# A change to a kernel

A Trainium2 kernel in raw Bass. Each change is traced through the code before it is run; then its result is given, and at the end why.

## The inputs

The reference program's inputs, by name, type and shape:

~~~text
x: float32 [4, 256, 128]
ctx_1024: float32 [4, 1601, 128]
fside_BxSxS2_0: float32 [4, 256, 1601]
mask_Bx1x1xS2_ff0: float32 [4, 1, 1, 1601]
L0_attn_Wqkv: float32 [384, 128]
L0_attn_Wo: float32 [128, 128]
L0_xattn_Wq: float32 [4, 128, 16, 64]
L0_xattn_Wk: float32 [4, 128, 16, 64]
L0_xattn_Wv: float32 [4, 128, 16, 64]
L0_xattn_Wo: float32 [4, 16, 64, 128]
L0_xattn_Wth: float32 [4, 1, 32]
L0_xattn_bth: float32 [4, 32]
L0_xattn_Wto: float32 [4, 32, 1]
L0_xattn_bto: float32 [4, 1]
L0_xattn_Wf1: float32 [4, 128, 512]
L0_xattn_bf1: float32 [4, 512]
L0_xattn_Wf2: float32 [4, 512, 128]
L0_xattn_bf2: float32 [4, 128]
L0_ffn_Wg: float32 [8, 128]
L0_ffn_W1: float32 [8, 256, 128]
L0_ffn_W2: float32 [8, 128, 256]
L0_ffn_W3: float32 [8, 256, 128]
~~~

## The kernel

This version passes the check below. Parts that the changes do not touch are left out, as marked.

~~~python
from contextlib import ExitStack
import concourse.bass as bass
from concourse import mybir
F32 = mybir.dt.float32
ALU = mybir.AluOpType
ACT = mybir.ActivationFunctionType
P = 128
B, S, D, T = 4, 256, 128, 1601
FT = S // P
L, HEADS, HD, HID = 4, 16, 64, 32
STEPS = L * B
PAIRS = HEADS // 2
UNITS = HEADS * FT
TT = -(-T // P)
LAST = T - (TT - 1) * P
TG = 4
CUT = 1024
FILT, FB = 512, 4
SH, SHD, GH = 16, 8, 4
SG = SH // GH
E, EH, CAP = 8, 256, 128
# ... lines 22 to 55 stand in the diff
    return p, parity
# ... lines 57 to 62 stand in the diff
            return ctx.enter_context(nc.sbuf_tensor(name, shape, F32))
        def sem(name):
            return ctx.enter_context(nc.semaphore(name))
        psum = ctx.enter_context(nc.psum_tensor("banks", [P, 8, 512], F32))
        ident = sb("ident", [P, P])
        half = sb("half", [P, 8])
        coef = sb("coef", [P, 2, (STEPS + 1) * HID])
        negc = sb("negc", [P, (STEPS + 1) * HID])
        nbto = sb("nbto", [P, STEPS + 1])
        xs = sb("xs", [P, STEPS + B, FT, D])
        dist = sb("dist", [P, 2, FT, T])
        maskb = sb("maskb", [P, T])
        nmask = sb("nmask", [P, T])
        relu = sb("relu", [P, 2, FT, T])
        nb_next = sb("nb_next", [P, FT, T])
        nb_cur = sb("nb_cur", [P, FT, T])
# ... lines 79 to 87 stand in the diff
        bf2 = sb("bf2", [P, D])
        xcur = sb("xcur", [P, FT, D])
        xn = sb("xn", [P, FT, D])
        xnT = sb("xnT", [P, S])
        q_sb = sb("q_sb", [P, 2, S])
        qk_sb = sb("qk_sb", [P, 2, 2, S])
        nmA = sb("nmA", [P, 4])
# ... lines 95 to 102 stand in the diff
        vv = sb("vv", [P, TILES])
        sd = sb("sd", [P, TILES])
        rs = sb("rs", [P, TILES])
        def sems(*names):
            return [sem(n) for n in names]
# ... lines 108 to 115 stand in the diff
                         "std_ready", "x_written", "xn_done")
        (scores, scored, exped, turned, turn_copied, on_done, rinv_done, mm, mm_copied,
         relu_done, term_done) = sems("scores", "scored", "exped", "turned", "turn_copied",
                                      "on_done", "rinv_done", "mm", "mm_copied", "relu_done", "term_done")
        (sa_qkv, sa_rope, sa_turned, sa_qkT, sa_qm, sa_scores, sa_scored, sa_exp, sa_pT, sa_pTc,
         sa_pv, sa_on, sa_oT, sa_oTc, sa_y) = sems(
            "sa_qkv", "sa_rope", "sa_turned", "sa_qkT", "sa_qm", "sa_scores", "sa_scored", "sa_exp", "sa_pT",
            "sa_pTc", "sa_pv", "sa_on", "sa_oT", "sa_oTc", "sa_y")
        (mo_x, mo_xT, mo_xTc, mo_sc, mo_scc, mo_max, mo_e, mo_w, mo_wT, mo_wTc, mo_h, mo_sil, mo_g, mo_y,
         mo_acc, out_ready) = sems(
            "mo_x", "mo_xT", "mo_xTc", "mo_sc", "mo_scc", "mo_max", "mo_e", "mo_w", "mo_wT", "mo_wTc", "mo_h",
            "mo_sil", "mo_g", "mo_y", "mo_acc", "out_ready")
        sa_x = sb("sa_x", [P, FT, D])
        sa_xT = sb("sa_xT", [P, S])
        cos = sb("cos", [P, FT, 2 * D])
        sin = sb("sin", [P, FT, 2 * D])
        wqkvT = sb("wqkvT", [P, 3 * D])
        woT = sb("woT", [P, D])
# ... lines 134 to 140 stand in the diff
        v_sa = flatT[:, 1536:1792].rearrange("p (a b) -> p a b", a=2)
        qkT = flatT[:, 1792:2304].rearrange("p (a b) -> p a b", a=2)
        o_sa = flatT[:, 2304:2560].rearrange("p (a b) -> p a b", a=2)
        oT_sa = flatT[:, 2560:2816]
        qm = flatV[:, 0:1024].rearrange("p (a b) -> p a b", a=GH)
# ... lines 146 to 151 left out
        flatR = relu[:, :, :, :].rearrange("p a b c -> p (a b c)")
# ... lines 153 to 156 left out
        x2 = flatD[:, 0:1024].rearrange("p (a b) -> p a b", a=TILES)
        acc = flatD[:, 1024:2048].rearrange("p (a b) -> p a b", a=TILES)
# ... lines 159 to 174 left out
        def tiles_of(g):
            return range(4 * g, min(4 * g + 4, TT))
        def rows_of(t):
            return P if t < TT - 1 else LAST
# ... lines 179 to 182 left out
        def _(sp):
            sp.sem_inc(scored, 2)
            sp.sem_inc(turned, 2 * TG)
            sp.sem_inc(turn_copied, 2)
            sp.sem_inc(on_done, 4)
            sp.sem_inc(mm_copied, 2)
            sp.sem_inc(term_done, 2)
# ... lines 190 to 194 left out
            sp.dma_start(maskb[:], d["mask"][0].to_broadcast([P, T])).then_inc(mask_ld, 16)
            sp.dma_start(dist[:, 0], f_tiles[0]).then_inc(dist_ld, 16)
            sp.wait_ge(nmask_done, 1)
            sp.dma_start(maskb[:], d["mask"][1].to_broadcast([P, T])).then_inc(mask_ld, 16)
            with sp.Fori(0, B) as b:
                sp.dma_start(sa_xT[:], d["xT"][b]).then_inc(xT_ld, 16)
                sp.dma_start(sa_x[:], x_tiles[b]).then_inc(x_ld, 16)
                sp.wait_ge(x_written, b + 1)
                apart(sp)
# ... lines 204 to 236 stand in the diff
                sp.dma_start(wexp[:, e], d["wexp"][e]).then_inc(exp_ld[e], 16)
            for e in range(2, E):
                sp.wait_ge(mo_y, 2 * (e - 1))
                sp.dma_start(wexp[:, e % 2], d["wexp"][e]).then_inc(exp_ld[e % 2], 16)
            sp.wait_ge(out_ready, 1)
            sp.dma_start(d["out"].rearrange("b (t p) d -> p (b t) d", p=P), yout).then_inc(out_st, 16)
            sp.wait_ge(out_st, 16)
        @block.gpsimd
        def _(pool):
            nc.gpsimd.memset(half[:], 0.5).then_inc(half_set, 1)
            pool.wait_ge(half_set, 1)
            def root(n, width):
# ... lines 249 to 258 stand in the diff
            def turn(out, in_, k=P):
                return nc.tensor.transpose(out, in_, ident[0:k, 0:k])
            pe.wait_ge(const_ld, 16 * 7)
            with pe.Fori(0, B) as b:
                pe.wait_ge(xT_ld, 16 * (b + 1))
                for ft in range(FT):
                    mat(psum[:, 6 + ft, 0:3 * D], sa_xT[:, ft * P:(ft + 1) * P], wqkvT[:], start=True, stop=True
                        ).then_inc(sa_qkv, 1)
                pe.wait_ge(sa_rope, b + 1)
                for a in range(2):
                    for ft in range(FT):
                        last = turn(psum[:, 6, (2 * a + ft) * P:(2 * a + ft + 1) * P], qkr[:, ft, a * D:(a + 1) * D])
                last.then_inc(sa_turned, 1)
                with pe.Fori(0, SG) as g:
                    group = b * SG + g
                    for h in range(GH):
                        pe.wait_ge(sa_qm, GH * group + h + 1)
                        mat(psum[:, h, 0:P], qm[:, h, 0:P], qkT[:, 1, 0:P], start=True, stop=True)
                        mat(psum[:, h, P:3 * P], qm[:, h, P:2 * P], qkT[:, 1, :], start=True, stop=True
                            ).then_inc(sa_scores, 1)
                    for h in range(GH):
# ... lines 280 to 282 left out
                        for c in range(3):
                            last = turn(psum[:, 4 + h % 2, c * P:(c + 1) * P], s_sa[:, h, c * P:(c + 1) * P])
                        last.then_inc(sa_pT, 1)
                    pe.wait_ge(sa_pTc, GH * group + GH)
                    for h in range(GH):
                        vs = [v_sa[:, ft, bass.ds(g * (GH * SHD) + h * SHD, SHD)] for ft in range(FT)]
                        o = [psum[:, 7, (a * GH + h) * SHD:(a * GH + h + 1) * SHD] for a in range(2)]
                        mat(o[0], pT_sa[:, h, 0:P], vs[0], start=True, stop=True)
                        mat(o[1], pT_sa[:, h, P:2 * P], vs[0], start=True, stop=False)
                        last = mat(o[1], pT_sa[:, h, 2 * P:3 * P], vs[1], start=False, stop=True)
                    last.then_inc(sa_pv, 1)
                pe.wait_ge(sa_on, (b + 1) * SG)
                for ft in range(FT):
                    last = turn(psum[:, 6, ft * P:(ft + 1) * P], o_sa[:, ft, :])
                last.then_inc(sa_oT, 1)
                pe.wait_ge(sa_oTc, b + 1)
                for ft in range(FT):
                    last = mat(psum[:, 7, ft * P:(ft + 1) * P], oT_sa[:, ft * P:(ft + 1) * P], woT[:],
# ... lines 301 to 342 stand in the diff
                                   start=True, stop=True)
                else:
                    for ft in range(FT):
                        for f in range(FB):
                            last = mat(ps[:, ft * P:(ft + 1) * P], hT[:, f, ft * P:(ft + 1) * P], wf2[:, f, :],
                                       start=(f == 0), stop=(f == FB - 1))
# ... lines 349 to 356 stand in the diff
                        z = min(a + 512, hi)
                        last = mat(psum[:, 2 * c + i, 0:z - a],
                                   qk_sb[:, parity, k // 2, (k % 2) * P:(k % 2 + 1) * P], ctxT[:, a:z],
                                   start=True, stop=True)
                    last.then_inc(scores, 1)
            def unit_turn(s, u, k, groups):
                n = s * UNITS + u
                for g in groups:
                    if g == 0:
                        pe.wait_ge(exped, n + 1)
                    pe.wait_ge(turn_copied, TG * n + g + 1)
                    for i, t in enumerate(tiles_of(g)):
# ... lines 369 to 415 stand in the diff
            last.then_inc(mo_xT, 1)
            pe.wait_ge(mo_xTc, 1)
            pe.wait_ge(gate_ld, 16)
            for c in range(2):
                last = mat(psum[0:E, 2 + c, :], wgT, x2T[:, c * 512:(c + 1) * 512], start=True, stop=True)
            last.then_inc(mo_sc, 1)
            for e in range(E):
# ... lines 423 to 425 left out
                for hh in range(2):
                    for c in range(2):
# ... lines 428 to 430 left out
                        for a in range(2):
                            last = mat(psum[:, 2 * (i % 2) + a, :],
# ... lines 433 to 452 left out
        def _(act):
            fun = nc.scalar.activation
            def bias_relu(n, buf, slot, first):
                act.wait_ge(term_done, n + 1)
# ... lines 457 to 460 left out
            with act.Fori(0, B * SG) as group:
# ... lines 462 to 470 left out
                for h in range(GH):
                    act.wait_ge(sa_pT, GH * group + h + 1)
                    fun(pT_sa[:, h, :], psum[:, 4 + h % 2, 0:3 * P], ACT.Copy).then_inc(sa_pTc, 1)
            def unit_exp(s, u, k):
                n = s * UNITS + u
# ... lines 476 to 478 left out
            def unit_copy(s, u, k, groups):
                n = s * UNITS + u
                for g in groups:
                    act.wait_ge(turned, TG * (n + 2) + g + 1)
                    if g == 0:
                        act.wait_ge(on_done, n + 3)
                    ts = tiles_of(g)
                    m = rows_of(ts[-1])
# ... lines 487 to 493 stand in the diff
                    bias_relu((s + 1) * HID + u, k % 2, dist[:, (s + 1) % 2], False)
                    if go:
                        unit_copy(s, u - 1, (k - 1) % 4, (0, 1))
                    unit_exp(s, u, k)
                    if go:
                        unit_copy(s, u - 1, (k - 1) % 4, (2, 3))
            with act.Fori(0, STEPS) as s:
                act.wait_ge(dist_ld, 16 * (s + 2))
                pairs_of(s, pair, act.Fori)
                unit_copy(s, UNITS - 1, 3, range(TG))
            act.wait_ge(mo_max, 1)
            fun(ex8, sc8, ACT.Exp, bias=sm8[:, 0:1]).then_inc(mo_e, 1)
            for i in range(4 * E):
# ... lines 507 to 509 left out
                fun(sil[:, i % 2, 0:512], psum[:, 2 * (i % 2), :], ACT.Silu).then_inc(mo_sil, 1)
        @block.vector
        def _(dve):
            v = nc.vector
            chain = {"base": 0, "n": 0}
            def link(ins):
                chain["n"] += 1
                ins.then_inc(dve_chain, 1)
                dve.wait_ge(dve_chain, chain["base"] + chain["n"])
            def norm(n, src, width, before, after, out, done):
                for t in range(width):
                    last = v.bn_stats(bn[:, t, :], src(t))
                link(last)
                apart(dve)
                for t in range(width):
                    last = v.bn_aggr(mv[:, t, :], bn[:, t, :])
                link(last)
                v.tensor_scalar(vv[:, 0:width], mv[:, 0:width, 1], before, None, ALU.add).then_inc(var_ready, 1)
                dve.wait_ge(std_ready, n + 1)
                link(v.tensor_scalar(rs[:, 0:width], sd[:, 0:width], after, None, ALU.add))
                link(v.reciprocal(rs[:, 0:width], rs[:, 0:width]))
# ... lines 531 to 543 stand in the diff
                    last.then_inc(term_done, 1)
            v.memset(q_sb[:], 0.0)
            dve.wait_ge(coef_ld, 16 * 4)
            v.tensor_scalar(negc[:], negc[:], -1.0, None, ALU.mult)
            link(v.tensor_scalar(nbto[:], nbto[:], -1.0, None, ALU.mult))
            dve.wait_ge(mask_ld, 16)
            v.tensor_scalar(nmask[:], maskb[:], -1.0, nbto[:, 0:1], ALU.mult, ALU.add).then_inc(nmask_done, 1)
            dve.wait_ge(nmask_done, 1)
            for ft in range(FT):
                last = v.tensor_copy(nb_next[:, ft, :], nmask[:])
            link(last)
            dve.wait_ge(const_ld, 16 * 7)
            setup = chain["n"]
            with dve.Fori(0, B) as b:
                chain["base"], chain["n"] = setup + b * CHAIN_SA, 0
                dve.wait_ge(sa_qkv, FT * (b + 1))
                for ft in range(FT):
                    ps = psum[:, 6 + ft, 0:2 * D]
# ... lines 562 to 567 left out
                v.tensor_tensor(qkr, rot1, rot2, ALU.add).then_inc(sa_rope, 1)
# ... lines 569 to 571 left out
                with dve.Fori(0, SG) as g:
# ... lines 573 to 576 left out
                    for h in range(GH):
                        dve.wait_ge(sa_scores, GH * group + h + 1)
                        for a, (lo, hi) in enumerate(((0, P), (P, 3 * P))):
                            apart(dve)
                            v.tensor_tensor_reduce(out=s_sa[:, h, lo:hi], in0=psum[:, h, lo:hi],
                                                   in1=cmask[:, lo:hi], scale=1.0, scalar=BIG, op0=ALU.add,
                                                   op1=ALU.min, accum_out=nm_sa[:, a, h:h + 1]).then_inc(sa_scored, 1)
                    for i in range(2):
                        bias_term(2 * group + i, i, False)
# ... lines 586 to 588 left out
                    v.tensor_tensor(o_sa[:, :, bass.ds(g * GH * SHD, GH * SHD)].rearrange("p a (h c) -> p a h c", c=SHD),
                                    psum[:, 7, 0:2 * GH * SHD].rearrange("p (a h c) -> p a h c", a=2, c=SHD),
                                    ri_sa[:].rearrange("p a (h o) -> p a h o", o=1).to_broadcast([P, 2, GH, SHD]),
                                    ALU.mult).then_inc(sa_on, 1)
                dve.wait_ge(sa_oT, b + 1)
                v.tensor_copy(oT_sa, psum[:, 6, 0:S]).then_inc(sa_oTc, 1)
                dve.wait_ge(sa_y, b + 1)
                dve.wait_ge(x_ld, 16 * (b + 1))
                link(v.tensor_tensor(xcur[:], sa_x[:], psum[:, 7, 0:S].rearrange("p (a c) -> p a c", a=2), ALU.add))
                norm(b, lambda t: xcur[:, t, :], FT, 1e-5, 0.0, lambda t: xs[:, b, t, :], x_written)
                chain_sa = chain["n"]
# ... lines 600 to 606 stand in the diff
                elif kind in ("Q", "Q0"):
                    for h in range(2):
                        k = slice(h * HD, (h + 1) * HD)
# ... lines 610 to 624 stand in the diff
                        last = v.tensor_scalar(hT[:, f, :], ps[:, i * S:(i + 1) * S], bf1[:, f:f + 1], 0.0,
                                               ALU.add, ALU.max)
                last.then_inc(mm_copied, 1)
            def unit_add(s, u, k):
                n = s * UNITS + u
                dve.wait_ge(turned, TG * (n + 1))
                for c, (lo, hi) in enumerate(((0, CUT), (CUT, T))):
                    dve.wait_ge(scores, 2 * n + c + 1)
# ... lines 633 to 635 left out
                    v.tensor_tensor_reduce(
                        out=prob[:, k % 2, lo:hi],
                        in0=psum[:, 2 * c:2 * c + 2, :].rearrange("p a b -> p (a b)")[:, 0:hi - lo],
                        in1=nb_cur[:, k % 2, lo:hi], scale=1.0, scalar=BIG if c == 0 else nmA[:, k:k + 1],
# ... lines 640 to 688 stand in the diff
                    if name == "Y2":
                        dve.wait_ge(mm, n + 1)
                        v.tensor_tensor(xs[:, s + B], xcur[:],
                                        psum[:, bank, 0:S].rearrange("p (a c) -> p a c", a=2), ALU.add
# ... lines 693 to 705 stand in the diff
            norm(first, lambda t: xs[:, STEPS + t // FT, t % FT, :], TILES, 0.0, 1e-6, lambda t: x2[:, t, :], mo_n)
            dve.wait_ge(mo_n, 1)
            link(v.tensor_tensor(acc.rearrange("p t d -> p (t d)"), x2.rearrange("p t d -> p (t d)"),
                                 xs[:, 0:B].rearrange("p b t d -> p (b t d)"), ALU.add))
            norm(first + 1, lambda t: acc[:, t, :], TILES, 1e-5, 0.0, lambda t: x2[:, t, :], mo_x)
# ... lines 711 to 713 left out
            v.tensor_copy(x2T, psum[:, 0:2, :].rearrange("p a b -> p (a b)")).then_inc(mo_xTc, 1)
            dve.wait_ge(mo_sc, 1)
            v.tensor_copy(sc8, psum[0:E, 2:4, :].rearrange("p a b -> p (a b)"))
            link(v.tensor_copy(work, psum[0:E, 2:4, :].rearrange("p a b -> p (a b)")))
            for r in range(CAP // 8):
                link(v.max(top8[:], work))
                if r == 0:
                    v.tensor_scalar(sm8[:, 0:1], top8[:, 0:1], -1.0, None, ALU.mult).then_inc(mo_max, 1)
# ... lines 722 to 728 left out
            v.tensor_scalar(w8, w8, sm8[:, 2:3], None, ALU.mult).then_inc(mo_w, 1)
            def gate(i):
# ... lines 731 to 734 left out
                v.tensor_tensor(gat[:, hh, c * 512:(c + 1) * 512], sil[:, i % 2, 0:512],
                                psum[:, 2 * (i % 2) + 1, :], ALU.mult).then_inc(mo_g, 1)
            for e in range(E):
# ... lines 738 to 744 left out
                for c in range(2):
                    dve.wait_ge(mo_y, 2 * e + c + 1)
                    for i in range(4):
                        t = 4 * c + i
                        last = v.scalar_tensor_tensor(out=acc[:, t, :], in0=psum[:, 4 + c, i * P:(i + 1) * P],
                                                      scalar=wT[:, t, e:e + 1], in1=acc[:, t, :],
                                                      op0=ALU.mult, op1=ALU.add)
                    last.then_inc(mo_acc, 1)
            dve.wait_ge(mo_acc, 2 * E)
            norm(first + 2, lambda t: acc[:, t, :], TILES, 1e-5, 0.0, lambda t: yout[:, t, :], out_ready)
def kernel(**inputs):
    import numpy as np
    import concourse.bacc as bacc
    from concourse.bass_utils import run_bass_kernel_spmd as run
    def f(name):
# ... lines 760 to 768 stand in the diff
    pos = np.arange(S, dtype=np.float32)
    freq = np.exp(-np.float32(np.log(10000.0)) * np.arange(0, SHD, 2, dtype=np.float32) / np.float32(SHD))
    angle = np.repeat(pos[:, None] * freq[None, :].astype(np.float32), 2, axis=1)
    sign = np.tile(np.array([-1.0, 1.0], np.float32), SHD // 2)
    wide = lambda a: np.tile(a.astype(np.float32), (1, 2 * SH)).reshape(FT, P, 2 * D).transpose(1, 0, 2)
    upper = np.where(np.arange(P)[None, :] > np.arange(P)[:, None], 1e30, 0.0).astype(np.float32)
    cmask = np.concatenate([upper, np.zeros((P, P), np.float32), upper], axis=1)
# ... lines 776 to 784 stand in the diff
        "bto": f("L0_xattn_bto").reshape(L)[steps].reshape(1, -1),
        "wf1": f("L0_xattn_Wf1"), "wf2": f("L0_xattn_Wf2").reshape(L, FB, P, D).transpose(0, 2, 1, 3),
        "bf1": f("L0_xattn_bf1").reshape(L, FB, P).transpose(0, 2, 1), "bf2": f("L0_xattn_bf2").reshape(L, 1, D),
        "wgT": f("L0_ffn_Wg").T,
        "wexp": np.concatenate([W1.transpose(0, 2, 1), W3.transpose(0, 2, 1), W2T], axis=2),
        "ident": np.eye(P, dtype=np.float32), "hmask": hmask.astype(np.float32), "cmask": cmask,
        "cos": wide(np.cos(angle)), "sin": wide(np.sin(angle) * sign),
    }
    arrays = {n: np.ascontiguousarray(a) for n, a in arrays.items()}
    nc = bacc.Bacc("TRN2", target_bir_lowering=False, num_devices=1)
    d = {n: nc.dram_tensor("in_" + n, a.shape, F32, kind="ExternalInput").ap() for n, a in arrays.items()}
    d["out"] = nc.dram_tensor("out", (B, S, D), F32, kind="ExternalOutput").ap()
    build(nc, d)
    return run(nc, [{"in_" + n: a for n, a in arrays.items()}], core_ids=[0]).results[0]["out"]
~~~

## The check

Each version is built for the chip and then run in the instruction-level simulator with its race detector on. The run must end, and the outputs must be finite and agree with the reference within bounds. A version can fail by a data race, a semaphore race, a deadlock, NaN or inf, wrong values, a read of memory that it has not written, or a refusal by the build. The simulator fills memory that was never written with NaN and refuses most reads of bytes that still belong to an earlier tile. The race detector takes semaphore waits and drains, with what follows from them, as order. Queue order serves between TensorE's matmuls and transposes, except in the row-tile case below; on another engine it does not order a compute instruction's write after an earlier compute instruction's read, whatever the distance. It also counts as data races, when nothing orders them, two engines on one PSUM bank and 32-partition quadrant, reads included; two matmuls from different row tiles of one tiling mode into one bank and quadrant; and two Pool instructions in which different Q7 cores both read or both write the same 16 partitions, the cores being counted from each operand's start partition. A wait on an engine's compute instruction covers its earlier compute instructions. Most reads of SBUF or PSUM bytes last written under another tensor's name are refused, padding included.

## Change 1, to the kernel above

~~~diff
--- before.py
+++ after.py
@@ -22,34 +22,34 @@
 TOK = B * S
 TILES = TOK // P
 BIG = 3.0e38
-START = ["XN1", "Q0", "QK0", "V0", "V1", "V2"]
-FIRST = [(None, "V3", "Q"), (None, "QK0", "V0"), ("PV", "V1", None), ("PV", "V2", None)]
-MIDDLE = [("PV", "V3", "Q"), ("PV", "QK", "V0"), ("PV", "OT", "V1"), ("PV", "Y", "V2")]
-FINAL = [("PV", "V3", None), ("PV", None, None), ("PV", "OT", None), ("PV", "Y", None)]
-TAIL = ["PV", "PV", "OT", "Y0", "XN2", "H0", "H1", "Y2"]
+START = ["XN1", "Q0", "QK0"]
+FIRST = [(None, "VO0", "Q"), (None, "QK0", None), ("PV", None, None), ("PV", None, None)]
+MIDDLE = [("PV", "VO", "Q"), ("PV", "QK", None), ("PV", "OT", None), ("PV", "Y", None)]
+FINAL = [("PV", "VO", None), ("PV", "XN1", None), ("PV", "OT", "Q"), ("PV", "Y", "QK")]
+TAIL = ["PV", "PV", "OT0", "Y0", "XN2", "H0", "H1", "Y2"]
 def flat(kind):
     return [name for slot in kind for name in slot if name]
-BASE_FIRST = len(START)
 PER_PAIR = len(flat(MIDDLE))
-BASE_MIDDLE = BASE_FIRST + len(flat(FIRST)) - PER_PAIR
+BASE_MIDDLE = len(flat(FIRST)) - PER_PAIR
 BASE_TAIL = BASE_MIDDLE + PER_PAIR * (PAIRS - 1) + len(flat(FINAL))
 TASKS = BASE_TAIL + len(TAIL)
-assert BASE_FIRST % 2 == BASE_MIDDLE % 2 == PER_PAIR % 2 == 0
 NORMS = 2
 CHAIN_SA = 3 + 4
 CHAIN_STEP = 2 * 4 + 1
 QK_AT = flat(MIDDLE).index("QK")
 def pairs_of(s, emit, each_j):
-    emit(s, 0, 0, FIRST, BASE_FIRST, 2)
-    emit(s, 1, 1, MIDDLE, BASE_MIDDLE + PER_PAIR, BASE_FIRST + flat(FIRST).index("QK0"))
+    def middle(p, half, kind, qk_task=None):
+        emit(s, p, half, kind, BASE_MIDDLE + PER_PAIR * p, (BASE_MIDDLE + PER_PAIR * half) % 2,
+             BASE_MIDDLE + PER_PAIR * (p - 1) + QK_AT if qk_task is None else qk_task)
+    emit(s, 0, 0, FIRST, 0, 0, None)
+    middle(1, 1, MIDDLE, flat(FIRST).index("QK0"))
     with each_j(1, PAIRS // 2 - 1) as j:
         for half in range(2):
-            p = 2 * j + half
-            emit(s, p, half, MIDDLE, BASE_MIDDLE + PER_PAIR * p, BASE_MIDDLE + PER_PAIR * (p - 1) + QK_AT)
-    for p, kind in ((PAIRS - 2, MIDDLE), (PAIRS - 1, FINAL)):
-        emit(s, p, p % 2, kind, BASE_MIDDLE + PER_PAIR * p, BASE_MIDDLE + PER_PAIR * (p - 1) + QK_AT)
+            middle(2 * j + half, half, MIDDLE)
+    middle(PAIRS - 2, 0, MIDDLE)
+    middle(PAIRS - 1, 1, FINAL)
 def pair_of(name, p, parity):
-    if name in ("Q", "QK", "QK0", "V0", "V1", "V2"):
+    if name in ("Q", "QK", "QK0"):
         return p + 1, 1 - parity
     if name in ("OT", "Y"):
         return p - 1, 1 - parity
@@ -57,6 +57,8 @@
 def weights_row(s, p):
     step, pair = (s, p) if p < PAIRS else (s + 1, p - PAIRS)
     return (step // B * PAIRS + pair) % (L * PAIRS)
+def task_number(s, local):
+    return len(START) + s * TASKS + local
 def build(nc, d):
     with ExitStack() as ctx:
         def sb(name, shape):
@@ -79,9 +81,9 @@
         ctxT = sb("ctxT", [P, T])
         prob = sb("prob", [P, 2, T])
         probT = sb("probT", [P, 2, TT, P])
-        val = sb("val", [P, 2, TT, P])
-        wqkv = sb("wqkv", [P, 2, 3, P])
-        wo = sb("wo", [P, 2, P])
+        ctxN = sb("ctxN", [P, TT, P])
+        wpair = sb("wpair", [P, 2, 5, P])
+        vo = sb("vo", [P, 2, 2, P])
         wf1 = sb("wf1", [P, FILT])
         wf2 = sb("wf2", [P, FB, D])
         bf1 = sb("bf1", [P, FB])
@@ -95,8 +97,8 @@
         nm = sb("nm", [P, 4])
         rsum = sb("rsum", [P, 4])
         rinv = sb("rinv", [P, 4])
-        On = sb("On", [P, 2, FT, P])
-        OT = sb("OT", [P, S])
+        On = sb("On", [P, 2, 4, P])
+        OT = sb("OT", [P, 4, P])
         hT = sb("hT", [P, FB, S])
         bn = sb("bn", [P, TILES, 6])
         mv = sb("mv", [P, TILES, 2])
@@ -108,8 +110,7 @@
         (const_ld, coef_ld, x_ld, xT_ld, out_st) = sems("const_ld", "coef_ld", "x_ld", "xT_ld", "out_st")
         (dist_ld, gate_ld, sa_ri, mo_n, carried) = sems("dist_ld", "gate_ld", "sa_ri", "mo_n", "carried")
         w_ld = sems("w_ld0", "w_ld1")
-        wo_ld = sems("wo_ld0", "wo_ld1")
-        (mask_ld, ctx_ld, ffn_ld) = sems("mask_ld", "ctx_ld", "ffn_ld")
+        (mask_ld, ctxT_ld, ctxN_ld, ffn_ld) = sems("mask_ld", "ctxT_ld", "ctxN_ld", "ffn_ld")
         exp_ld = sems("expert_ld0", "expert_ld1")
         (half_set, coef_neg, nmask_done, nb_copied, dve_chain, var_ready, std_ready, x_written,
          xn_done) = sems("half_set", "coef_neg", "nmask_done", "nb_copied", "dve_chain", "var_ready",
@@ -134,7 +135,7 @@
         hmask = sb("hmask", [P, SH])
         cmask = sb("cmask", [P, 3 * P])
         flatT = probT[:, :, :, :].rearrange("p a b c -> p (a b c)")
-        flatV = val[:, :, :, :].rearrange("p a b c -> p (a b c)")
+        flatV = ctxN[:, :, :].rearrange("p a b -> p (a b)")
         qkr = flatT[:, 0:512].rearrange("p (a b) -> p a b", a=2)
         rot1 = flatT[:, 512:1024].rearrange("p (a b) -> p a b", a=2)
         rot2 = flatT[:, 1024:1536].rearrange("p (a b) -> p a b", a=2)
@@ -204,33 +205,39 @@
             sp.wait_ge(dist_ld, 16)
             sp.dma_start(dist[:, 1], f_tiles[1]).then_inc(dist_ld, 16)
             for p in range(2):
-                sp.dma_start(wqkv[:, p], d["wqkv"][p]).then_inc(w_ld[p], 16)
-                sp.dma_start(wo[:, p], d["wo"][p]).then_inc(wo_ld[p], 16)
-            with sp.Fori(0, STEPS) as s:
-                sp.wait_ge(x_written, B + s)
-                sp.dma_start(ctxT[:], d["ctxT"][s % B]).then_inc(ctx_ld, 16)
-                layer = s // B
+                sp.dma_start(wpair[:, p], d["wpair"][p]).then_inc(w_ld[p], 16)
+            def load_ctxT(s):
+                sp.dma_start(ctxT[:], d["ctxT"][s % B]).then_inc(ctxT_ld, 16)
+            def load_ctxN(s):
+                rows = d["ctx"][s % B]
+                whole = (TT - 1) * P
+                sp.dma_start(ctxN[:, 0:TT - 1], rows[0:whole].rearrange("(t p) d -> p t d", p=P)).then_inc(ctxN_ld, 16)
+                sp.dma_start(ctxN[0:LAST, TT - 1], rows[whole:T]).then_inc(ctxN_ld, 16)
+            def load_ffn(s):
+                layer = s // B % L
                 for dst, name in ((wf1, "wf1"), (wf2, "wf2"), (bf1, "bf1")):
                     sp.dma_start(dst[:], d[name][layer]).then_inc(ffn_ld, 16)
                 sp.dma_start(bf2[:], d["bf2"][layer].to_broadcast([P, D])).then_inc(ffn_ld, 16)
+            load_ctxT(0)
+            load_ctxN(0)
+            load_ffn(0)
+            with sp.Fori(0, STEPS) as s:
                 sp.wait_ge(dist_ld, 16 * (s + 2))
                 sp.wait_ge(relu_done, HID * (s + 1))
                 sp.dma_start(dist[:, s % 2], f_tiles[(s + 2) % B]).then_inc(dist_ld, 16)
                 sp.wait_ge(nmask_done, s + 2)
                 sp.dma_start(maskb[:], d["mask"][(s + 2) % B].to_broadcast([P, T])).then_inc(mask_ld, 16)
-                def load_wo(p):
-                    y = (BASE_TAIL + TAIL.index("Y0") if p == PAIRS - 1 else
-                         BASE_MIDDLE + PER_PAIR * (p + 1) + flat(FINAL if p == PAIRS - 2 else MIDDLE).index("Y"))
-                    sp.wait_ge(mm, s * TASKS + y + 1)
-                    sp.dma_start(wo[:, p % 2], d["wo"][weights_row(s, p + 2)]).then_inc(wo_ld[p % 2], 16)
                 for p in range(PAIRS):
-                    v3 = (BASE_FIRST + flat(FIRST).index("V3") if p == 0 else
-                          BASE_MIDDLE + PER_PAIR * p + flat(MIDDLE).index("V3"))
-                    sp.wait_ge(mm, s * TASKS + v3 + 1)
-                    sp.dma_start(wqkv[:, p % 2], d["wqkv"][weights_row(s, p + 2)]).then_inc(w_ld[p % 2], 16)
-                    if p >= 1:
-                        load_wo(p - 1)
-                load_wo(PAIRS - 1)
+                    at = (flat(FIRST).index("VO0") if p == 0 else
+                          BASE_MIDDLE + PER_PAIR * p + flat(MIDDLE).index("VO"))
+                    sp.wait_ge(mm, task_number(s, at) + 1)
+                    sp.dma_start(wpair[:, p % 2], d["wpair"][weights_row(s, p + 2)]).then_inc(w_ld[p % 2], 16)
+                sp.wait_ge(scores, 2 * UNITS * (s + 1))
+                load_ctxT(s + 1)
+                sp.wait_ge(mm, task_number(s, BASE_TAIL + 1) + 1)
+                load_ctxN(s + 1)
+                sp.wait_ge(x_written, B + s + 1)
+                load_ffn(s + 1)
             sp.wait_ge(mo_x, 1)
             sp.dma_start(wgT, d["wgT"]).then_inc(gate_ld, 16)
             for e in range(2):
@@ -249,10 +256,10 @@
                 pool.wait_ge(var_ready, n + 1)
                 nc.gpsimd.tensor_tensor(sd[:, 0:width], vv[:, 0:width], half[:, 0:width], ALU.pow
                                         ).then_inc(std_ready, 1)
-            with pool.Fori(0, B + NORMS * STEPS) as n:
+            with pool.Fori(0, B + 1 + NORMS * STEPS) as n:
                 root(n, FT)
             for n in range(3):
-                root(B + NORMS * STEPS + n, TILES)
+                root(B + 1 + NORMS * STEPS + n, TILES)
         @block.tensor
         def _(pe):
             mat = nc.tensor.matmul
@@ -301,42 +308,33 @@
                                start=True, stop=True)
                 last.then_inc(sa_y, 1)
             def task(kind, s, local, bank, p, parity):
-                n, ps = s * TASKS + local, psum[:, bank, :]
-                if kind == "XN1":
-                    pe.wait_ge(mm_copied, n + 2)
-                    pe.wait_ge(xn_done, NORMS * s + 1)
-                elif kind in ("OT", "Y", "V0", "V1", "V2", "V3", "Q", "QK", "H1"):
-                    pe.wait_ge(mm_copied, n + 1)
-                else:
-                    pe.wait_ge(mm_copied, n + 2)
+                n, ps = task_number(s, local), psum[:, bank, :]
+                pe.wait_ge(mm_copied, n + (2 if kind[-1] == "0" or kind in ("XN2", "Y2") else 1))
                 if kind[0] == "X":
-                    if kind == "XN2":
-                        pe.wait_ge(xn_done, NORMS * s + 2)
+                    pe.wait_ge(xn_done, 1 if isinstance(s, int) else NORMS * (s + 1) + (1 if kind == "XN2" else 0))
                     for ft in range(FT):
                         last = turn(ps[:, ft * P:(ft + 1) * P], xn[:, ft, :])
                 elif kind in ("Q", "Q0"):
                     pe.wait_ge(w_ld[parity], 16 * (s * (PAIRS // 2) + p // 2 + 1))
-                    last = mat(ps[:, 0:S], wqkv[:, parity, 0, :], xnT[:], start=True, stop=True)
+                    last = mat(ps[:, 0:S], wpair[:, parity, 0, :], xnT[:], start=True, stop=True)
                 elif kind in ("QK", "QK0"):
-                    last = mat(ps, wqkv[:, parity, 1, :], q_sb[:, :, :].rearrange("p h c -> p (h c)"),
+                    last = mat(ps, wpair[:, parity, 1, :], q_sb[:, :, :].rearrange("p h c -> p (h c)"),
                                start=True, stop=True)
-                elif kind[0] == "V":
-                    for i, t in enumerate(tiles_of(int(kind[1]))):
-                        m = rows_of(t)
-                        last = mat(ps[0:m, i * P:(i + 1) * P], ctxT[:, t * P:t * P + m], wqkv[:, parity, 2, :],
-                                   start=True, stop=True)
-                elif kind == "OT":
+                elif kind in ("VO", "VO0"):
+                    last = mat(ps[:, 0:2 * P], wpair[:, parity, 2, :],
+                               wpair[:, parity, 3:5, :].rearrange("p h c -> p (h c)"), start=True, stop=True)
+                elif kind in ("OT", "OT0"):
                     pe.wait_ge(on_done, 4 + s * UNITS + 4 * (p + 1))
+                    for k in range(4):
+                        last = turn(ps[:, k * P:(k + 1) * P], On[:, parity, k, :])
+                elif kind in ("Y", "Y0"):
                     for ft in range(FT):
-                        last = turn(ps[:, ft * P:(ft + 1) * P], On[:, parity, ft, :])
-                elif kind in ("Y", "Y0"):
-                    pe.wait_ge(wo_ld[parity], 16 * (s * (PAIRS // 2) + p // 2 + 1))
-                    for ft in range(FT):
-                        last = mat(ps[:, ft * P:(ft + 1) * P], OT[:, ft * P:(ft + 1) * P], wo[:, parity, :],
-                                   start=True, stop=True)
+                        for h in range(2):
+                            last = mat(ps[:, ft * P:(ft + 1) * P], OT[:, 2 * h + ft, :], vo[:, parity, h, :],
+                                       start=(h == 0), stop=(h == 1))
                 elif kind[0] == "H":
                     if kind == "H0":
-                        pe.wait_ge(ffn_ld, 64 * (s + 1))
+                        pe.wait_ge(ffn_ld, 16 * 4 * (s + 1))
                     for i in range(2):
                         f = 2 * int(kind[1]) + i
                         last = mat(ps[:, i * S:(i + 1) * S], wf1[:, f * P:(f + 1) * P], xnT[:],
@@ -349,8 +347,8 @@
                 last.then_inc(mm, 1)
             def unit_scores(s, u, k, parity, qk_task):
                 n = s * UNITS + u
-                if k == 0:
-                    pe.wait_ge(mm_copied, s * TASKS + qk_task + 3)
+                if qk_task is not None:
+                    pe.wait_ge(mm_copied, task_number(s, qk_task) + 3)
                 for c, (lo, hi) in enumerate(((0, CUT), (CUT, T))):
                     pe.wait_ge(scored, 2 * n + c + 1)
                     for i, a in enumerate(range(lo, hi, 512)):
@@ -369,47 +367,52 @@
                         m = rows_of(t)
                         last = turn(psum[0:m, 4 + g % 2, i * P:(i + 1) * P], prob[:, k % 2, t * P:t * P + m])
                     last.then_inc(turned, 1)
-            def unit_pv(s, u, k, local, bank, parity, v3_task):
+            def unit_pv(s, u, k, local, bank):
                 n = s * UNITS + u
                 pe.wait_ge(turn_copied, TG * (n + 1) + 2)
-                pe.wait_ge(mm_copied, s * TASKS + local + 1)
-                if k == 0:
-                    pe.wait_ge(mm_copied, s * TASKS + v3_task + 3)
+                pe.wait_ge(mm_copied, task_number(s, local) + 1)
                 for t in range(TT):
-                    m, h = rows_of(t), k // 2
-                    last = mat(psum[:, bank, 0:HD], probT[0:m, k % 2, t, :],
-                               val[0:m, parity, t, h * HD:(h + 1) * HD], start=(t == 0), stop=(t == TT - 1))
+                    m = rows_of(t)
+                    last = mat(psum[:, bank, 0:P], probT[0:m, k % 2, t, :], ctxN[0:m, t, :],
+                               start=(t == 0), stop=(t == TT - 1))
                 last.then_inc(mm, 1)
-            def pair(s, p, parity, kind, base, qk_task):
+            def pair(s, p, parity, kind, base, odd, qk_task):
                 off = 0
                 for k in range(4):
                     u = 4 * p + k
-                    unit_scores(s, u, k, parity, qk_task)
-                    go = kind is not FIRST or k >= 1
-                    if go:
+                    if kind is not FIRST or k >= 1:
+                        unit_scores(s, u, k, parity, qk_task if k == 0 else None)
                         unit_turn(s, u - 1, (k - 1) % 4, (0, 1))
                     if kind[k][0]:
-                        unit_pv(s, u - 2, (k - 2) % 4, base + off, 6 + off % 2,
-                                parity if k >= 2 else 1 - parity, base + flat(kind).index("V3"))
+                        if kind is FIRST and k == 2:
+                            pe.wait_ge(ctxN_ld, 32 * (s + 1))
+                        unit_pv(s, u - 2, (k - 2) % 4, base + off, 6 + (odd + off) % 2)
                         off += 1
-                    if go:
+                    if kind is not FIRST or k >= 1:
                         unit_turn(s, u - 1, (k - 1) % 4, (2, 3))
                     for name in kind[k][1:]:
                         if name:
-                            task(name, s, base + off, 6 + off % 2, *pair_of(name, p, parity))
+                            task(name, s, base + off, 6 + (odd + off) % 2, *pair_of(name, p, parity))
                             off += 1
+            def first_scores(s):
+                pe.wait_ge(ctxT_ld, 16 * (s + 1))
+                unit_scores(s, 0, 0, 0, None)
+            for i, name in enumerate(START):
+                task(name, -1, TASKS - len(START) + i, 6 + i % 2, PAIRS, 0)
+            pe.wait_ge(mm_copied, len(START) + 2)
+            first_scores(0)
             with pe.Fori(0, STEPS) as s:
-                pe.wait_ge(ctx_ld, 16 * (s + 1))
-                for i, name in enumerate(START):
-                    task(name, s, i, 6 + i % 2, 0, 0)
                 pairs_of(s, pair, pe.Fori)
-                unit_turn(s, UNITS - 1, 3, range(TG))
                 for i, name in enumerate(TAIL):
                     at = (BASE_TAIL + i, 6 + (BASE_TAIL + i) % 2)
                     if name == "PV":
-                        unit_pv(s, UNITS - 2 + i, 2 + i, *at, 1, None)
+                        unit_pv(s, UNITS - 2 + i, 2 + i, *at)
+                        if i == 0:
+                            unit_turn(s, UNITS - 1, 3, range(TG))
                     else:
                         task(name, s, *at, PAIRS - 1, 1)
+                    if name == "Y0":
+                        first_scores(s + 1)
             pe.wait_ge(mo_x, 1)
             for t in range(TILES):
                 last = turn(psum[:, t // 4, t % 4 * P:(t % 4 + 1) * P], x2[:, t, :])
@@ -487,7 +490,7 @@
                     fun(probT[0:m, k % 2, ts[0]:ts[-1] + 1, :],
                         psum[0:m, 4 + g % 2, 0:len(ts) * P].rearrange("p (t q) -> p t q", q=P), ACT.Copy
                         ).then_inc(turn_copied, 1)
-            def pair(s, p, parity, kind, base, qk_task):
+            def pair(s, p, parity, kind, base, odd, qk_task):
                 for k in range(4):
                     u = 4 * p + k
                     go = kind is not FIRST or k >= 1
@@ -531,13 +534,13 @@
                 for t in range(width):
                     last = v.tensor_scalar(out(t), src(t), mv[:, t, 0:1], rs[:, t:t + 1], ALU.subtract, ALU.mult)
                 last.then_inc(done, 1)
-            def bias_term(n, buf, first, tiles=range(FT)):
+            def bias_term(n, buf, first, tiles=range(FT), out=nb_next):
                 if 0 in tiles:
                     dve.wait_ge(relu_done, n + 1)
                     dve.wait_ge(term_done, n + 2)
                 for ft in tiles:
                     start = nmask[:, :] if first else nb_next[:, ft, :]
-                    last = v.scalar_tensor_tensor(out=nb_next[:, ft, :], in0=relu[:, buf, ft, :],
+                    last = v.scalar_tensor_tensor(out=out[:, ft, :], in0=relu[:, buf, ft, :],
                                                   scalar=negc[:, bass.ds(n, 1)], in1=start,
                                                   op0=ALU.mult, op1=ALU.add)
                 if FT - 1 in tiles:
@@ -600,7 +603,7 @@
             assert chain_sa == CHAIN_SA, chain_sa
             after_sa = setup + B * CHAIN_SA
             def copy(kind, s, local, bank, p, parity):
-                n, ps = s * TASKS + local, psum[:, bank, :]
+                n, ps = task_number(s, local), psum[:, bank, :]
                 dve.wait_ge(mm, n + 1)
                 if kind[0] == "X":
                     last = v.tensor_copy(xnT[:], ps[:, 0:S])
@@ -610,15 +613,13 @@
                         last = v.tensor_scalar(q_sb[k, h, :], ps[k, 0:S], -float(HD) ** -0.5, None, ALU.mult)
                 elif kind in ("QK", "QK0"):
                     last = v.tensor_copy(qk_sb[:, parity], ps.rearrange("p (h c) -> p h c", h=2))
-                elif kind[0] == "V":
-                    ts = tiles_of(int(kind[1]))
-                    m = rows_of(ts[-1])
-                    last = v.tensor_copy(val[0:m, parity, ts[0]:ts[-1] + 1, :],
-                                         ps[0:m, 0:len(ts) * P].rearrange("p (t c) -> p t c", c=P))
-                elif kind == "OT":
-                    last = v.tensor_copy(OT[:], ps[:, 0:S])
+                elif kind in ("VO", "VO0"):
+                    last = v.tensor_copy(vo[:, parity], ps[:, 0:2 * P].rearrange("p (h c) -> p h c", h=2))
+                elif kind in ("OT", "OT0"):
+                    last = v.tensor_copy(OT[:], ps.rearrange("p (k c) -> p k c", k=4))
                 elif kind in ("Y", "Y0"):
-                    last = v.tensor_tensor(xcur[:], xcur[:], ps[:, 0:S].rearrange("p (a c) -> p a c", a=2), ALU.add)
+                    before = xs[:, s] if isinstance(p, int) and p == 0 else xcur[:]
+                    last = v.tensor_tensor(xcur[:], before, ps[:, 0:S].rearrange("p (a c) -> p a c", a=2), ALU.add)
                 elif kind[0] == "H":
                     for i in range(2):
                         f = 2 * int(kind[1]) + i
@@ -640,49 +641,58 @@
                         op0=ALU.add, op1=ALU.min, accum_out=(nmA if c == 0 else nm)[:, k:k + 1]).then_inc(scored, 1)
             def unit_norm(s, u, k, local, bank, parity):
                 n = s * UNITS + u
-                dve.wait_ge(mm, s * TASKS + local + 1)
+                dve.wait_ge(mm, task_number(s, local) + 1)
                 v.reciprocal(rinv[:, k:k + 1], rsum[:, k:k + 1]).then_inc(rinv_done, 1)
                 dve.wait_ge(rinv_done, n + 1)
-                v.tensor_scalar(On[:, parity, k % 2, (k // 2) * HD:(k // 2 + 1) * HD],
-                                psum[:, bank, 0:HD], rinv[:, k:k + 1], None, ALU.mult
+                v.tensor_scalar(On[:, parity, k, :], psum[:, bank, 0:P], rinv[:, k:k + 1], None, ALU.mult
                                 ).then_inc(mm_copied, 1)
                 v.memset(tick[:], 0.0).then_inc(on_done, 1)
-            def pair(s, p, parity, kind, base, qk_task):
+            def pair(s, p, parity, kind, base, odd, qk_task):
                 off = 0
                 for k in range(4):
                     u = 4 * p + k
                     unit_add(s, u, k)
-                    bias_term((s + 1) * HID + u, k % 2, kind is FIRST and k == 0, [0])
+                    term = ((s + 1) * HID + u, k % 2, kind is FIRST and k == 0)
+                    out = nb_cur if kind is FINAL and k == 3 else nb_next
+                    bias_term(*term, [0], out)
+                    if kind is FINAL and k == 0:
+                        dve.wait_ge(x_written, s + 2)
+                        norm(B + 1 + NORMS * s, lambda t: xs[:, s + 1, t, :], FT, 0.0, 1e-6,
+                             lambda t: xn[:, t, :], xn_done)
                     for name in kind[k]:
                         if name == "PV":
-                            unit_norm(s, u - 2, (k - 2) % 4, base + off, 6 + off % 2,
+                            unit_norm(s, u - 2, (k - 2) % 4, base + off, 6 + (odd + off) % 2,
                                       parity if k >= 2 else 1 - parity)
                         elif name:
-                            copy(name, s, base + off, 6 + off % 2, *pair_of(name, p, parity))
+                            copy(name, s, base + off, 6 + (odd + off) % 2, *pair_of(name, p, parity))
                         off += 1 if name else 0
-                    bias_term((s + 1) * HID + u, k % 2, kind is FIRST and k == 0, [1])
+                    bias_term(*term, [1], out)
+            chain["base"], chain["n"] = after_sa, 0
+            dve.wait_ge(x_written, 1)
+            norm(B, lambda t: xs[:, 0, t, :], FT, 0.0, 1e-6, lambda t: xn[:, t, :], xn_done)
+            dve.wait_ge(term_done, HID + 2)
+            v.tensor_copy(nb_cur[:], nb_next[:]).then_inc(nb_copied, 1)
+            for i, name in enumerate(START):
+                copy(name, -1, TASKS - len(START) + i, 6 + i % 2, PAIRS, 0)
+            after_start = after_sa + chain["n"]
             with dve.Fori(0, STEPS) as s:
-                chain["base"], chain["n"] = after_sa + s * CHAIN_STEP, 0
-                dve.wait_ge(x_written, s + 1)
-                norm(B + NORMS * s, lambda t: xs[:, s, t, :], FT, 0.0, 1e-6, lambda t: xn[:, t, :], xn_done)
-                v.tensor_copy(xcur[:], xs[:, s])
+                chain["base"], chain["n"] = after_start + s * CHAIN_STEP, 0
+                dve.wait_ge(nb_copied, 1)
                 dve.wait_ge(term_done, HID * (s + 1) + 2)
-                v.tensor_copy(nb_cur[:], nb_next[:])
                 dve.wait_ge(mask_ld, 16 * (s + 2))
                 v.tensor_scalar(nmask[:], maskb[:], -1.0, nbto[:, bass.ds(s + 1, 1)], ALU.mult, ALU.add
                                 ).then_inc(nmask_done, 1)
                 dve.wait_ge(nmask_done, s + 2)
-                for i, name in enumerate(START):
-                    copy(name, s, i, 6 + i % 2, 0, 0)
                 pairs_of(s, pair, dve.Fori)
                 for i, name in enumerate(TAIL):
-                    n, bank = s * TASKS + BASE_TAIL + i, 6 + (BASE_TAIL + i) % 2
+                    local, bank = BASE_TAIL + i, 6 + (BASE_TAIL + i) % 2
+                    n = task_number(s, local)
                     if name == "XN2":
                         dve.wait_ge(mm_copied, n + 2)
-                        norm(B + NORMS * s + 1, lambda t: xcur[:, t, :], FT, 0.0, 1e-6, lambda t: xn[:, t, :],
+                        norm(B + 2 + NORMS * s, lambda t: xcur[:, t, :], FT, 0.0, 1e-6, lambda t: xn[:, t, :],
                              xn_done)
-                        dve.wait_ge(xn_done, NORMS * (s + 1))
-                        dve.wait_ge(ffn_ld, 64 * (s + 1))
+                        dve.wait_ge(xn_done, 1 + NORMS * (s + 1))
+                        dve.wait_ge(ffn_ld, 16 * 4 * (s + 1))
                         link(v.tensor_tensor(xcur[:], xcur[:],
                                              bf2[:].rearrange("p (o c) -> p o c", o=1).to_broadcast([P, FT, D]),
                                              ALU.add))
@@ -693,13 +703,13 @@
                                         ).then_inc(mm_copied, 1)
                         v.memset(tick[:], 0.0).then_inc(x_written, 1)
                     elif name == "PV":
-                        unit_norm(s, UNITS - 2 + i, 2 + i, BASE_TAIL + i, bank, 1)
+                        unit_norm(s, UNITS - 2 + i, 2 + i, local, bank, 1)
                     else:
-                        copy(name, s, BASE_TAIL + i, bank, PAIRS - 1, 1)
+                        copy(name, s, local, bank, PAIRS - 1, 1)
                 chain_step = chain["n"]
             assert chain_step == CHAIN_STEP, chain_step
-            chain["base"], chain["n"] = after_sa + STEPS * CHAIN_STEP, 0
-            first = B + NORMS * STEPS
+            chain["base"], chain["n"] = after_start + STEPS * CHAIN_STEP, 0
+            first = B + 1 + NORMS * STEPS
             dve.wait_ge(x_written, B + STEPS)
             dve.wait_ge(dist_ld, 16 * (STEPS + 2))
             dve.wait_ge(relu_done, HID * (STEPS + 1))
@@ -760,9 +770,12 @@
         return np.ascontiguousarray(inputs[name])
     x, ctx = f("x"), f("ctx_1024")
     Wq, Wk, Wv, Wo = (f("L0_xattn_W" + c) for c in "qkvo")
-    by_pair = lambda w: w.reshape(L, D, PAIRS, P).transpose(0, 2, 1, 3).reshape(L * PAIRS, D, P)
-    WkT = Wk.reshape(L, D, PAIRS, P).transpose(0, 2, 3, 1).reshape(L * PAIRS, P, D)
-    wqkv = np.stack([by_pair(Wq), WkT, by_pair(Wv)], axis=2)
+    by_pair = lambda w: w.reshape(L, D, PAIRS, P).transpose(0, 2, 1, 3)
+    turned = lambda w: w.reshape(L, D, PAIRS, P).transpose(0, 2, 3, 1)
+    wo_apart = np.zeros((L, PAIRS, 2, HD, 2, D), np.float32)
+    for h in range(2):
+        wo_apart[:, :, h, :, h, :] = Wo.reshape(L, PAIRS, 2, HD, D)[:, :, h]
+    wpair = np.concatenate([by_pair(Wq), turned(Wk), turned(Wv), wo_apart.reshape(L, PAIRS, P, 2 * D)], axis=3)
     steps = [s // B % L for s in range(STEPS + 1)]
     W1, W3, W2 = f("L0_ffn_W1"), f("L0_ffn_W3"), f("L0_ffn_W2")
     W2T = W2.transpose(0, 2, 1).reshape(E, 2, P, D).transpose(0, 2, 1, 3).reshape(E, P, 2 * D)
@@ -776,9 +789,9 @@
     hmask = np.where(np.arange(P)[:, None] // SHD == np.arange(SH)[None, :], -float(SHD) ** -0.5, 0.0)
     arrays = {
         "x": x, "xT": x.transpose(0, 2, 1), "fside": f("fside_BxSxS2_0"),
-        "mask": f("mask_Bx1x1xS2_ff0").reshape(B, 1, T), "ctxT": ctx.transpose(0, 2, 1),
+        "mask": f("mask_Bx1x1xS2_ff0").reshape(B, 1, T), "ctxT": ctx.transpose(0, 2, 1), "ctx": ctx,
         "wqkvT": f("L0_attn_Wqkv").T, "woT": f("L0_attn_Wo").T,
-        "wqkv": wqkv, "wo": Wo.reshape(L * PAIRS, P, D),
+        "wpair": wpair.reshape(L * PAIRS, P, 5, P),
         "wth": f("L0_xattn_Wth").reshape(L, HID)[steps].reshape(1, -1),
         "bth": f("L0_xattn_bth")[steps].reshape(1, -1),
         "wto": f("L0_xattn_Wto").reshape(L, HID)[steps].reshape(1, -1),
~~~

### Trace

1. The diff by hunk.
- Schedule lists: V tasks become VO; XN1/Q/QK of the next step move into FINAL. Bases and `odd` change.
- `task_number`: START moves before the step loop.
- Buffers: `val` becomes `ctxN` (aliased by `flatV`); `wqkv`, `wo` become `wpair`; `vo` is new; `On`, `OT` grow.
- Semaphores: `wo_ld`, `ctx_ld` go; `ctxT_ld`, `ctxN_ld` come.
- SP: loads for step s+1 are issued at the end of step s.
- Pool: one more norm.
- PE: `task`, `unit_scores`, `unit_pv`, `pair`, `first_scores`, new TAIL order.
- DVE: `bias_term` gets `out`, a norm moves into FINAL, and `nb_cur` is copied once.
- Host: `wpair` and `ctx` arrays.

2. Space, per partition: `val` 13312 to `ctxN` 6656; weights 4096 to 5120; `vo` +2048; `On` +2048; `OT` +1024. The net change is 512 bytes less, so there is still room. `flatV` shrinks from 3328 to 1664 columns; printed `qm` needs 1024. Lines 146 to 151 are left out, so any other slice of it cannot be judged.

3. Counts. FIRST has 5 tasks, MIDDLE 9, FINAL 10, so BASE_MIDDLE = -4, pair 1 starts at 5, FINAL at 59, BASE_TAIL = 69 and TASKS = 77. START gets numbers 3 - 77 + 74 + i = 0, 1, 2. TASKS is odd, so do two consecutive tasks share a bank? START ends in bank 6 and local 0 is in bank 6; local 76 (Y2) is in bank 6 and the next local 0 again. That task is VO0, and `n + (2 if kind[-1] == "0"` makes it wait for every earlier copy. Elsewhere banks alternate: pair 1 has odd = 1 and starts in bank 7 after local 4 in bank 6; FINAL's local 68 is bank 6 and TAIL's local 69 is bank 7. No bank conflict here.

4. Task inputs behind the n+1 wait, which covers tasks up to n-2. MIDDLE: Q at 2, QK at 4; OT at 6, Y at 8. FINAL: XN1 at 3, Q at 6, QK at 9; OT at 5, Y at 8. Every producer is at least two tasks back. FIRST's QK0 directly follows Q and has the n+2 wait. These all hold.

5. Weights. START's Q0 waits `w_ld[0]` >= 16*(-4+4+1) = 16. FINAL's Q has p = 8, parity 0, and waits 16*(4s+5); one initial load plus four per step gives 4(s+1)+1 = 4s+5. A slot is reloaded after its pair's VO, its last reader. Pair 0's row for s+1 comes from `weights_row(s, 8)`. Correct.

6. ctx loads. `load_ctxT(s + 1)` follows `scores` >= 64(s+1), all 32 units of step s; `first_scores(s + 1)` waits 16*(s+2). `load_ctxN(s + 1)` follows task 70, the PV of unit 31; the reader waits the full 32*(s+1). The last tile has 65 rows and `ctxN[0:m, t, :]` reads only these. Initial loads stand after the SP loop that waits `x_written` up to 4. Could SP and PE block each other? SP's earlier waits in step s need only VO tasks and relu counts, all before TAIL, so no cycle appears.

7. Norms. `xn_done` is 1 after the start norm, 2s+2 after FINAL's norm and 2s+3 after XN2's; the PE waits are NORMS*(s+1) and that plus 1, the same numbers. Pool runs B+1+2*STEPS norms, and the DVE uses indices B, B+1+2s, B+2+2s. Links per step are 4+4+1 = 9 = CHAIN_STEP; `after_start` adds the first four. `xs[:, s + 1]` needs `x_written` >= s+2, met since the self-attention loop or step s+1-B wrote it.

8. `nb_cur`. The last bias term writes it: is the write ordered after its reads? Tile 0 was read by unit 30's add; `dve.wait_ge(term_done, n + 2)` waits on unit 30's bias term, issued later on the same engine. Tile 1 is read by unit 31's add in the same slot; the PV's `dve.wait_ge(rinv_done, n + 1)` comes between and covers it. The next step's reads follow `term_done` >= 32(s+1)+2. The copy that reads `nb_next` is covered by `nb_copied`. No race is left there.

9. `xcur`, `On`, `OT`, `vo`. `middle(1, ...)` passes integer 1, so its Y has p = 0 and starts from `xs[:, s]`; the loop's p is not an integer. `On` of a pair is read by OT one pair later, after `on_done`. OT copies and VO copies wait `mm` of their own task, after the earlier PE readers. Host `wo_apart` places head h's rows in column block h, so the VO product gives Wv_h Wo_h per head. The algebra is right.

10. `xnT` has moved in time. The declaration is a single `xnT = sb("xnT", [P, S])`. Its only printed writer is the copy `if kind[0] == "X": last = v.tensor_copy(xnT[:], ps[:, 0:S])`, for XN1 and XN2 alike. Its readers are Q/Q0 and H0/H1. Which value does each Q see?
- s = 0: START's XN1 fills it from `xs[:, 0]`; Q0 (pair 0), FIRST's Q (pair 1) and MIDDLE's Qs (pairs 2 to 7) read that. Right.
- s = 0, FINAL: XN1 fills it from `xs[:, 1]`; Q for pair 0 of step 1 reads that. Right.
- s = 0, TAIL: XN2 overwrites it with the normed `xcur` of step 0; H0 and H1 read that.
- s = 1, FIRST `(None, "VO0", "Q")`: pair 1's Q reads `xnT`. START no longer runs in the loop, and neither FIRST nor MIDDLE has an X task, so it still holds step 0's FFN input.
- s = 1, MIDDLE: the Qs for pairs 2 to 7 read the same stale value.
The old START began each step with XN1, which restored it. A middle step (s = 8) and the last (s = 15) repeat this: seven of eight pairs use queries of another batch element's state.

11. Could it surface as a race or NaN? XN2's copy waits `mm` after the earlier Q readers, and FIRST's Q waits `mm_copied` past XN2's copy. The access is ordered and the data are finite, so only the numbers are wrong. The error passes through qk, scores and softmax into `xs[:, s + B]` for all steps from 1 on, then into the output. Its size depends on the weights: small scores would soften it.

12. Weighing. Bank order, semaphore counts, the `nb_cur` handover and the loads close on printed lines. The stale `xnT` is certain on every schedule and raises no earlier error. Left-out aliases of `flatV` remain a minor doubt. The forecast is a run that ends with finite outputs that disagree with the reference; the chance of passing is that the bounds swallow wrong queries.

Verdict before the run: it gives wrong values (chance of passing: 9 in 100).

### Result

The version failed with a semaphore race.

~~~text
SemaphoreRace: The program ends on core 0 but no engine of the core is ordered after these semaphore increments. Wait for each on core 0 before the program ends (a plain Pool drain also waits for Pool's own DMAs):
  semaphore $114 ctxN_ld: SP (I-247) (incremented it to 544)
~~~

## Trying a fix

The message concerns `ctxN_ld`. `load_ctxN` runs once before the loop and once per step, 17 times, adding 32 each: 544. The PE waits `32 * (s + 1)`, at most 512, so the increments of the last `load_ctxN(s + 1)` have no waiter. The change set this off by loading ahead. It names only the DMA that reaches 544, the one of `LAST` = 65 rows. The last `load_ffn` (1088 against 1024) and the last slot 1 weights (1040 against 1024) also lack a direct wait; later 128-partition DMAs likely cover those. SP must wait for all three totals after the loop, which keeps the schedule. Behind this stands step 10's stale `xnT`: XN2 overwrites what pairs 1 to 7 still need. XN2 needs its own buffer; `sa_xT` has the right shape and no printed use after self-attention.

~~~diff
--- before.py
+++ after.py
@@ -239,4 +239,7 @@
                 sp.wait_ge(x_written, B + s + 1)
                 load_ffn(s + 1)
+            sp.wait_ge(ctxN_ld, 32 * (STEPS + 1))
+            sp.wait_ge(ffn_ld, 16 * 4 * (STEPS + 1))
+            sp.wait_ge(w_ld[1], 16 * (STEPS * (PAIRS // 2) + 1))
             sp.wait_ge(mo_x, 1)
             sp.dma_start(wgT, d["wgT"]).then_inc(gate_ld, 16)
@@ -338,5 +341,5 @@
                     for i in range(2):
                         f = 2 * int(kind[1]) + i
-                        last = mat(ps[:, i * S:(i + 1) * S], wf1[:, f * P:(f + 1) * P], xnT[:],
+                        last = mat(ps[:, i * S:(i + 1) * S], wf1[:, f * P:(f + 1) * P], sa_xT[:],
                                    start=True, stop=True)
                 else:
@@ -607,5 +610,5 @@
                 dve.wait_ge(mm, n + 1)
                 if kind[0] == "X":
-                    last = v.tensor_copy(xnT[:], ps[:, 0:S])
+                    last = v.tensor_copy((sa_xT if kind == "XN2" else xnT)[:], ps[:, 0:S])
                 elif kind in ("Q", "Q0"):
                     for h in range(2):
~~~

The waits ask for exactly the totals 544, 1088 and 1040, all from DMAs that SP has already issued, so they cannot block. `sa_xT` takes no new space: its last self-attention read precedes the first XN2 copy through `mm`, and H0 and H1 wait `mm_copied` past that copy. `xnT` then keeps the XN1 values for every Q of a step. The remaining risk is a left-out use of `sa_xT`, or of `ctxN` in the closing phase. Chance of passing: 83 in 100.

The patched version passed the check.

The pass confirms the `ctxN_ld` wait; the patched version was not run on a chip. The patch cures the reported fault and, by the code, step 10's stale `xnT`; no run tested those hunks alone. The try's "SP must wait for all three totals" is too strong: the message asks for `ctxN_ld` alone, and the kernel before the change passed with both `w_ld` counts at 1040 and no printed wait on them above 1024. The waits on `ffn_ld` and `w_ld[1]` may be more than the check needs. All three stand before `mo_x`, so `wgT` also waits for surplus loads; after the wait on `out_st` they would hold back no load. That the later DMAs cover the other two, and that left-out lines spare `sa_xT`, rested on guesses.

## Why change 1 failed

The deciding rule is the message's own: before the program ends, some engine must be ordered after every semaphore increment that a DMA makes. Before the change, `ctx_ld` was raised once per step, and the PE waited for `16 * (s + 1)` in that same step, so no context load was left over.

Why only one of the surplus loads is named is likely a matter of its shape. By the Trainium skill's page "DMA: Bandwidth & Descriptors", a DMA issued from SP over 65 partitions runs on k = 13 engines, and the sequencer writes the other 3 counts. The 128-partition loads use all 16 engines, which the `out` store and its `out_st` wait likely order; no message confirms this.

The second fault is one of data: a buffer that is filled ahead for the next step must not be overwritten before that step's last reader. No wait restores the value, since the accesses are already ordered.

On a chip this looks like a checker matter. The page says a semaphore write lands after every earlier write of that SDMA engine, and the later `out` store spans 128 partitions. The surplus `ctxN` data is never read as `ctxN` by a further step. Not run.

The trace in hindsight. Step 6 fell short. It closed the loads with "the reader waits the full 32*(s+1)" and asked whether data arrive before use and whether SP and PE block each other, not whether every load is waited for. It never ran s = 15, where SP issues `load_ctxN(16)` and no step 16 follows. Step 6 did write that `first_scores(s + 1)` waits `16*(s+2)`, which reaches 272 and consumes the last `ctxT` load; the same sum for `ctxN_ld` was missing. Its sentence that SP's earlier waits "need only VO tasks and relu counts" leaves out `dist_ld` and `nmask_done`; both are met before TAIL as well, so its finding of no cycle stands. Step 5 likewise worked out the last wait for parity 0 only, where FINAL's Q reaches 1040; parity 1 stops at 1024.

Step 12's weighing that "semaphore counts" and "the loads close on printed lines" therefore did not cover the end of the program, and its forecast of a run that ends with finite outputs missed the reported fault. Step 10 holds on the printed code. The wrong values themselves were never shown by a run, because the semaphore race was reported first.

To carry over. When loads are moved ahead to prefetch the next trip, run the last trip and compare each load semaphore's final count with the largest wait on it. A surplus is a fault for the check only where nothing else orders an engine after it before the program ends. Look first at DMAs that do not span all 16 engines.
